# A change to a kernel

A Trainium2 kernel in raw Bass. Each change is traced through the code before it is run; then its result is given, and at the end why.

## The inputs

From the reference program:

~~~python
kernel_name = 'mk_macaron_d1_jaxref_r4_4761e6'
_drawn_inputs = setup_inputs
def setup_inputs(seed: int=0):
    np.random.seed(seed)
    _w = jnp.asarray
    def _L0_attn_setup():
        import jax, jax.numpy as jnp
        import numpy as np
        H = 256
        B_SZ = 4
        L = 512
        key = jax.random.key(seed)
        ks = jax.random.split(key, 7)
        s_in = 1.0 / np.sqrt(H)
        x = jax.random.normal(ks[0], (B_SZ, L, H), dtype=jnp.float32)
        W_proj = jax.random.uniform(ks[1], (4 * H, H), minval=-s_in, maxval=s_in, dtype=jnp.float32)
        W_delta = jax.random.uniform(ks[2], (H, H), minval=-s_in, maxval=s_in, dtype=jnp.float32)
        b_delta = jax.random.uniform(ks[3], (H,), minval=-s_in, maxval=s_in, dtype=jnp.float32)
        A = 0.02 * jax.random.normal(ks[4], (1, 1, H), dtype=jnp.float32)
        Bp = 0.02 * jax.random.normal(ks[5], (1, H, 1), dtype=jnp.float32)
        D = jnp.ones((1,), dtype=jnp.float32)
        return {'x': x, 'W_proj': W_proj, 'A': A, 'Bp': Bp, 'D': D, 'W_delta': W_delta, 'b_delta': b_delta}
    _L0_attn_in = _L0_attn_setup()
    def _L0_ffn_setup():
        import math
        import jax, jax.numpy as jnp
        import numpy as np
        CAPACITY_FACTOR = 1.25
        key = jax.random.key(seed)
        ks = jax.random.split(key, 5)
        B, S, H, F, E = (4, 1024, 256, 256, 32)
        scale_in = 1.0 / math.sqrt(H)
        scale_mid = 1.0 / math.sqrt(F)
        return {'x': jax.random.normal(ks[0], (B, S, H), dtype=jnp.float32), 'w_router': jax.random.normal(ks[1], (H, E), dtype=jnp.float32) * scale_in, 'w_gate': jax.random.normal(ks[2], (E, H, F), dtype=jnp.float32) * scale_in, 'w_up': jax.random.normal(ks[3], (E, H, F), dtype=jnp.float32) * scale_in, 'w_down': jax.random.normal(ks[4], (E, F, H), dtype=jnp.float32) * scale_mid}
    _L0_ffn_in = _L0_ffn_setup()
    _d = {'L0_attn_x': _L0_attn_in['x'], 'L0_attn_W_proj': _L0_attn_in['W_proj'], 'L0_attn_A': _L0_attn_in['A'], 'L0_attn_Bp': _L0_attn_in['Bp'], 'L0_attn_D': _L0_attn_in['D'], 'L0_attn_W_delta': _L0_attn_in['W_delta'], 'L0_attn_b_delta': _L0_attn_in['b_delta'], 'L0_ffn_w_router': _L0_ffn_in['w_router'], 'L0_ffn_w_gate': _L0_ffn_in['w_gate'], 'L0_ffn_w_up': _L0_ffn_in['w_up'], 'L0_ffn_w_down': _L0_ffn_in['w_down']}
    _x0 = _d['L0_attn_x']
    _d['L0_attn_x'] = jax.random.normal(jax.random.fold_in(jax.random.key(seed), 1), (8, 2048, 256), dtype=_x0.dtype)
    del _x0
    return _d
def setup_inputs(seed=0):
    import zlib
    import numpy as np
    out = dict(_drawn_inputs(seed))
    spreads = {}
    factors = {}
    for name, (base, spread) in spreads.items():
        noise = np.random.default_rng([zlib.crc32(name.encode()), seed]).standard_normal(out[name].shape)
        drawn = base * np.exp(spread * noise) if base else spread * noise
        out[name] = jnp.asarray(drawn.astype(out[name].dtype))
    for name, factor in factors.items():
        out[name] = (out[name] * factor).astype(out[name].dtype)
    return out
~~~

## The kernel

This version passes the check below. Parts that the changes do not touch are left out, as marked.

~~~python
from contextlib import ExitStack
import concourse.bass as bass
from concourse import mybir
ALU = mybir.AluOpType
ACT = mybir.ActivationFunctionType
AX = mybir.AxisListType.X
F32 = mybir.dt.float32
F32R = mybir.dt.float32r
BF16 = mybir.dt.bfloat16
U32 = mybir.dt.uint32
P = 128
H = 256
# ... lines 13 to 15 left out
BATCH, SEQ = 8, 2048
T = BATCH * SEQ
NT = T // P
TB = SEQ // P
# ... lines 20 to 22 left out
CH = 2
NC = TB // CH
NU = BATCH * NC
CT = CH * P
EPS = 1e-5
# ... lines 28 to 32 left out
XR = 3
NQ4 = NT // 4
PASSED = {}
def apart(eng):
    eng.sem_inc(PASSED[eng.engine], 1)
class Count:
    def __init__(self, sem, credit=0):
        self.sem, self.credit = sem, credit
    def at(self, n):
        assert n + self.credit >= 1
        return n + self.credit
# ... lines 44 to 47 left out
        self.sem, self.n = sem, 0
# ... lines 49 to 51 left out
def macaron(nc, x, w_proj0, w_delta_t, w_c, w_c_t, w_r_t, a_vec, b_vec, d_vec, b_delta,
            w_router, w_gate, w_up, w_down, c_f32, c_bf16, c_u32, out):
    with ExitStack() as ctx:
# ... lines 55 to 61 left out
        def count(name, credit=0):
            return Count(sem(name), credit)
# ... lines 64 to 91 left out
        class Stream:
            X = sb([P, XR, TB, H], F32, name="x")
            SLOTS = 4 * XR
            loaded = [sem(f"x_in{k}") for k in range(4 * XR)]
            stored = [sem(f"x_out{k}") for k in range(4 * XR)]
# ... lines 97 to 100 left out
            def pair(self, n):
                b = (n + 2 * self.first) // NC % XR
                return self.X[:, b, CH * n % TB:CH * n % TB + CH, :]
            def tile(self, k):
                return self.X[:, (k + 4 * self.first) // TB % XR, k % TB, :]
            def quarter(self, q):
                return self.X[:, (q + self.first) // 4 % XR, 4 * (q % 4):4 * (q % 4) + 4, :]
# ... lines 108 to 115 left out
            def store(self, sp, q, based):
                sp.wait_ge(based.sem, based.at(2 * q + 2))
# ... lines 118 to 121 left out
        class Tail:
            def __init__(self, stack, tag, turn_banks, logit_banks, count_bank, raw_bank, spare_bank, groups, stream, slots):
                self.bt, self.bl, self.bc, self.br = turn_banks, logit_banks, count_bank, raw_bank
                self.banks = [spare_bank if lo else logit_banks[t % len(logit_banks)] for t, lo, hi in CHOICES]
                self.groups, self.stream, self.slots = groups, stream, slots
                self.group_of = [g for g, (lo, hi) in enumerate(groups) for _ in range(lo, hi)]
                s = lambda shape, dt=F32, name="r": sb(shape, dt, stack, name)
                gt = CH * max(hi - lo for lo, hi in groups)
                self.bs = s([P, 2, gt, 6])
                self.mv = s([P, 2, gt, 2])
                self.rb, self.nb, self.ve, self.mn = (s([P, XR, TB]) for _ in range(4))
                self.s1, self.s2 = s([P, XR, TB]), s([P, XR, TB])
                self.xn = s([P, XR, TB, RW], F32, "xn")
                self.xt = s([P, 2, HC, 2 * CH, P])
                self.lt = s([P, 2, P])
                self.d = s([P, TB, E])
                self.cand = s([P, TB, E])
                self.oh = s([P, 2, TB, E], BF16)
                self.small = s([P, 2, 9, TB])
                self.slot = s([P, XR, TB], U32)
                self.carry = s([P, E], BF16)
                self.cr = s([P, E])
                self.stats_in = count(f"{tag}_bn")
# ... lines 145 to 150 stand in the diff
                self.evac = count(f"{tag}_evac", 2)
                self.raw = count(f"{tag}_raw_logits", 2)
                self.kept = count(f"{tag}_raw_kept", 1)
                self.logits = count(f"{tag}_logits", 2)
                self.shifted = count(f"{tag}_shifted", 2)
                self.chosen = count(f"{tag}_chosen")
                self.expd = count(f"{tag}_exp")
                self.ohd = count(f"{tag}_onehot")
                self.cnt = count(f"{tag}_count")
                self.cread = count(f"{tag}_count_read")
                self.carried = count(f"{tag}_carried")
                self.ready = count(f"{tag}_slots", 3)
                self.total = sem(f"{tag}_total")
                self.scattered = [sem(f"{tag}_scattered{k}") for k in range(XR)]
                self.pool_links = Links(sem(f"{tag}_pool"))
                self.post_links = Links(sem(f"{tag}_post"))
            def dve_setup(self, dve):
                self.shifted.grant(dve)
                self.ready.grant(dve)
                dve.memset(self.carry[:], 0.0).then_inc(self.carried.sem, 1)
            def dve_stats(self, dve, n):
                lo = self.groups[self.group_of[n]][0]
                for j in range(CH):
                    ins = dve.bn_stats(self.bs[:, self.group_of[n] % 2, CH * (n - lo) + j, :],
                                       self.stream.tile(CH * n + j))
                ins.then_inc(self.stats_in.sem, 1)
            def dve_aggr(self, dve, g):
                lo, hi = self.groups[g]
                dve.wait_ge(self.rdone.sem, self.rdone.at(g - 1))
                dve.wait_ge(self.stats_in.sem, self.stats_in.at(hi))
                apart(dve)
                for i in range(CH * (hi - lo)):
                    ins = dve.bn_aggr(self.mv[:, g % 2, i, :], self.bs[:, g % 2, i, :])
                ins.then_inc(self.stats.sem, 1)
            def pool_setup(self, pool):
                self.rdone.grant(pool)
            def pool_rstd(self, pool, g):
                lo, hi = self.groups[g]
                t, r, n = lo // NC, lo // NC % XR, CH * (hi - lo)
                k = slice(CH * lo % TB, CH * lo % TB + n)
                if lo % NC == 0:
                    pool.wait_ge(self.ready.sem, self.ready.at(min(t - 2, BATCH - 2)))
                    pool.wait_ge(self.normed.sem, self.normed.at(NC * (t - 2)))
                    pool.wait_ge(self.based.sem, self.based.at(NC * (t - 2)))
                pool.wait_ge(self.stats.sem, self.stats.at(g + 1))
                apart(pool)
                links = self.pool_links
                nc.gpsimd.tensor_scalar(self.ve[:, r, k], self.mv[:, g % 2, 0:n, 1], EPS, None, ALU.add)
                nc.gpsimd.tensor_scalar(self.mn[:, r, k], self.mv[:, g % 2, 0:n, 0], -1.0, None,
                                        ALU.mult).then_inc(links.sem, 1)
                pool.wait_ge(links.sem, links.next())
                apart(pool)
                nc.gpsimd.tensor_tensor(self.rb[:, r, k], self.ve[:, r, k], NHALF[:, 0:n],
                                        ALU.pow).then_inc(links.sem, 1)
                pool.wait_ge(links.sem, links.next())
                apart(pool)
                nc.gpsimd.tensor_tensor(self.nb[:, r, k], self.mn[:, r, k], self.rb[:, r, k],
                                        ALU.mult).then_inc(self.rdone.sem, 1)
                nc.gpsimd.tensor_scalar(self.s1[:, r, k], self.rb[:, r, k], 0.5, 1.0, ALU.mult, ALU.add)
                pool.wait_ge(self.rdone.sem, self.rdone.at(g + 1))
# ... lines 211 to 216 stand in the diff
                pool.wait_ge(self.scaled.sem, self.scaled.at(self.group_of[n] + 1))
                apart(pool)
                for j in range(CH):
                    k = CH * n % TB + j
                    x_t = self.stream.tile(CH * n + j)
                    ins = nc.gpsimd.tensor_scalar(x_t, x_t, self.s1[:, t % XR, k:k + 1], self.s2[:, t % XR, k:k + 1],
                                                  ALU.mult, ALU.add)
                ins.then_inc(self.based.sem, 1)
            def pool_scatter(self, pool, c, u):
                t, lo, hi = CHOICES[c]
                tiles = (lo + 2 * u, lo + 2 * u + 1)
                pool.wait_ge(self.ready.sem, self.ready.at(c + 1))
                apart(pool)
                for k in tiles:
                    nc.gpsimd.indirect_dma_start(
                        out=self.slots, out_offset=bass.IndirectOffsetOnAxis(ap=self.slot[:, t % XR, k:k + 1], axis=0),
                        in_=self.xn[:, t % XR, k, :], in_offset=None, bounds_check=DROP - 1, oob_is_err=False,
                    ).then_inc(self.scattered[t % XR], 16)
            def all_scattered(self, sp):
                for k in range(XR):
                    sp.wait_ge(self.scattered[k], 16 * TB * len(range(k, BATCH, XR)))
            def act_setup(self, act):
                self.evac.grant(act)
                self.kept.grant(act)
                self.normed.grant(act)
            def act_norm(self, act, n):
                t = n // NC
                if n % NC == 0 and t >= XR:
                    act.wait_ge(self.scattered[t % XR], 16 * TB * (t // XR))
                act.wait_ge(self.rdone.sem, self.rdone.at(self.group_of[n] + 1))
                apart(act)
                for j in range(CH):
                    k = CH * n % TB + j
                    ins = act.activation(self.xn[:, t % XR, k, 0:H], self.stream.tile(CH * n + j), ACT.Identity,
                                         bias=self.nb[:, t % XR, k:k + 1], scale=self.rb[:, t % XR, k:k + 1])
                ins.then_inc(self.normed.sem, 1)
            def act_evac(self, act, n):
                p, o = n // 2, n % 2 * CH
                act.wait_ge(self.turned.sem, self.turned.at(n + 1))
                act.wait_ge(self.raw.sem, self.raw.at(p - 1))
                act.copy(self.xt[:, p % 2, :, o:o + CH, :],
                         ps[:, self.bt[n % len(self.bt)], :].rearrange("p (a b c) -> p a b c", a=HC, b=CH)
                         ).then_inc(self.evac.sem, 1)
            def act_keep(self, act, p):
                act.wait_ge(self.raw.sem, self.raw.at(p + 1))
                act.wait_ge(self.logits.sem, self.logits.at(p - 1))
# ... lines 263 to 268 stand in the diff
                for j in range(CH):
                    k = CH * n % TB + j
                    x_t = self.stream.tile(CH * n + j)
                    ins = act.activation(x_t, x_t, ACT.Identity, bias=self.s2[:, t % XR, k:k + 1],
                                         scale=self.s1[:, t % XR, k:k + 1])
                ins.then_inc(self.based.sem, 1)
            def act_exp(self, act, c):
                n = CHOICES[c][2] - CHOICES[c][1]
                act.wait_ge(self.chosen.sem, self.chosen.at(c + 1))
                act.activation(self.d[:, 0:n], self.d[:, 0:n], ACT.Exp).then_inc(self.expd.sem, 1)
            def pe_setup(self, pe):
                self.logits.grant(pe)
                self.raw.grant(pe)
            def pe_turn(self, pe, n):
                pe.wait_ge(self.normed.sem, self.normed.at(n + 1))
                pe.wait_ge(self.evac.sem, self.evac.at(n + 1 - len(self.bt)))
                for j in range(CH):
                    for h in range(HC):
                        o = (h * CH + j) * P
                        ins = pe.transpose(ps[:, self.bt[n % len(self.bt)], o:o + P],
                                           self.xn[:, n // NC % XR, CH * n % TB + j, h * P:(h + 1) * P], IDENT)
# ... lines 290 to 298 left out
            def pe_logits(self, pe, p):
                c = choice_of(2 * p)
                t, lo, hi = CHOICES[c]
                pe.wait_ge(self.kept.sem, self.kept.at(p + 1))
                if 2 * p == NC * t + lo // CH and self.banks[c] in self.banks[:c]:
                    last_use = max(b for b in range(c) if self.banks[b] == self.banks[c])
                    pe.wait_ge(self.shifted.sem, self.shifted.at(last_use + 1))
                o = 2 * p % NC * CH * E
                pe.transpose(ps[:, self.banks[c], o:o + P], self.lt[:, p % 2, :], IDENT).then_inc(self.logits.sem, 1)
            def pe_count(self, pe, c):
                n = CHOICES[c][2] - CHOICES[c][1]
# ... lines 310 to 320 left out
            def pe_total(self, pe):
                pe.wait_ge(self.carried.sem, self.carried.at(len(CHOICES) + 1))
                pe.wait_ge(self.cread.sem, self.cread.at(len(CHOICES)))
                pe.matmul(ps[:, self.bc, 0:E], ONES, self.carry[:], start=True, stop=True).then_inc(self.total, 1)
            def dve_empty(self, dve):
# ... lines 326 to 330 left out
                dve.tensor_scalar(free, free, float(BIG), None, ALU.mult).then_inc(links.sem, 1)
                dve.wait_ge(links.sem, links.next())
                dve.tensor_copy(EMPTY[:], free)
            def post(self, dve, c, step):
                t, lo, hi = CHOICES[c]
                n, tiles = hi - lo, slice(lo, hi)
# ... lines 337 to 340 left out
                mx, rr, se, gt, ci, acc, t1, t2, std = (s[:, k, 0:n] for k in range(9))
                row = self.xn[:, t % XR, tiles]
                if step == 0:
                    dve.wait_ge(self.logits.sem, self.logits.at(NC // 2 * t + hi // CH // 2))
# ... lines 345 to 347 left out
                if step == 1:
                    dve.wait_ge(self.shifted.sem, self.shifted.at(c + 1))
                    dve.scalar_tensor_tensor(cand, d, 0.0, mid(REV, n), ALU.is_ge,
                                             ALU.mult).then_inc(self.chosen.sem, 1)
# ... lines 352 to 355 left out
                if step == 2:
                    dve.tensor_tensor(std, self.ve[:, t % XR, tiles], self.rb[:, t % XR, tiles], ALU.mult)
                    dve.tensor_scalar(row[:, :, R_B], self.mn[:, t % XR, tiles], -1.0, None, ALU.mult)
                    dve.tensor_copy(row[:, :, R_ID].bitcast(U32), TOK[:, TB * t + lo:TB * t + hi])
# ... lines 360 to 362 left out
                    dve.tensor_scalar(row[:, :, R_A], std, 0.5, None, ALU.add)
                    dve.reciprocal(gt, se).then_inc(links.sem, 1)
                    dve.wait_ge(links.sem, links.next())
                if step == 3:
                    dve.wait_ge(self.cnt.sem, self.cnt.at(c + 1))
                    dve.tensor_tensor(cand, oh, ct, ALU.mult).then_inc(self.cread.sem, 1)
# ... lines 369 to 373 left out
                    dve.scalar_tensor_tensor(t1, rr, float(-CAP), ci, ALU.mult, ALU.add).then_inc(links.sem, 1)
                    dve.tensor_tensor(self.carry[:], self.carry[:], self.cr[:], ALU.add).then_inc(self.carried.sem, 1)
                    dve.wait_ge(links.sem, links.next())
                    dve.scalar_tensor_tensor(t2, t1, float(DROP - 1 - BIG), acc, ALU.add, ALU.mult).then_inc(links.sem, 1)
                    dve.scalar_tensor_tensor(row[:, :, R_G], gt, 0.5, acc, ALU.mult, ALU.mult)
                    dve.wait_ge(links.sem, links.next())
                    dve.tensor_scalar(t1, t2, float(BIG), None, ALU.add).then_inc(links.sem, 1)
                    dve.wait_ge(links.sem, links.next())
                    dve.tensor_copy(self.slot[:, t % XR, tiles], t1).then_inc(self.ready.sem, 1)
        WRAW = sb([P, 6, F], name="wraw")
        w_views = [w.rearrange("e (a p) f -> e p a f", p=P) for w in (w_gate, w_up, w_down)]
        w_in = sem("e_w_in")
        WC, WCT = sb([P, HC, H], name="wc"), sb([P, HC, H], name="wct")
        VEC = sb([P, 6, HC], name="vec")
        s_att = sem("p3_w_in")
        def first_weights(sp, e):
            for k, v in enumerate(w_views):
                sp.dma_start(WRAW[:, 2 * k:2 * k + 2, :], v[e % E]).then_inc(w_in, 16)
# ... lines 392 to 399 stand in the diff
            return next(c for c, (t, lo, hi) in enumerate(CHOICES) if NC * t + lo // CH <= n < NC * t + hi // CH)
        def batches(S, at):
            return [t for t in range(BATCH) if NC * t + at == S]
        def route():
            with ExitStack() as st:
                stream = Stream(0, x, x1_rows)
                groups = []
                for t in range(BATCH):
                    w = 2 if t in (0, BATCH - 1) else 4
                    groups += [(NC * t + lo, NC * t + lo + w) for lo in range(0, NC, w)]
                tail = Tail(st, "p1", (0, 1), (2, 3), 4, 6, 7, groups, stream, slots1)
                LEAD, POST, SCATTER, BASE = 4, 11, 15, 3
                s_const = sem("const_in")
                s_w = sem("w_in")
                s_prep, s_prepd = sem("prep"), sem("prep_done")
                WIN = sb([P, 6, H], F32, st, "win")
                DV = sb([P, 1], F32, st, "dv")
# ... lines 417 to 419 left out
                def _(sp):
# ... lines 421 to 436 left out
                    for q in range(NQ4):
                        stream.store(sp, q, tail.based)
                        if q >= 1 and q - 1 + 4 * XR < NQ4:
                            stream.load(sp, q - 1 + 4 * XR)
# ... lines 441 to 448 left out
                def _(pool):
# ... lines 450 to 452 left out
                    for S in range(-LEAD, NU + SCATTER):
                        for g, (lo, hi) in enumerate(groups):
                            if lo - LEAD == S:
# ... lines 456 to 458 left out
                        for u in range(NC):
                            for c in choices(S, SCATTER + u):
                                if 2 * u < CHOICES[c][2] - CHOICES[c][1]:
                                    tail.pool_scatter(pool, c, u)
                @block.scalar
                def _(act):
                    tail.act_setup(act)
                    tail.based.grant(act)
                    for S in range(NU + 14):
                        for c in choices(S, POST + 2):
                            tail.act_exp(act, c)
                        if S < NU:
                            tail.act_norm(act, S)
                        if 0 <= S - 1 < NU:
                            tail.act_evac(act, S - 1)
                        if S % 2 == 1 and 0 <= S - 3 < NU:
                            tail.act_keep(act, (S - 3) // 2)
                        if 0 <= S - BASE < NU:
                            tail.act_base(act, S - BASE)
                @block.vector
                def _(dve):
                    dve.wait_ge(s_const, 64)
                    tail.dve_setup(dve)
                    for S in range(-LEAD, NU + 15):
                        for q in range(4):
                            for c in choices(S, POST + q):
                                tail.post(dve, c, q)
                        for g, (lo, hi) in enumerate(groups):
                            if lo - LEAD == S:
                                for n in range(lo, hi):
                                    if n % 2 == 0:
                                        stream.arrived(dve, n // 2)
                                    tail.dve_stats(dve, n)
                                tail.dve_aggr(dve, g)
                        if S == 2:
                            dve.wait_ge(s_prep, 1)
                            dve.tensor_copy(WT[:], ps[:, 5, :].rearrange("p (a b) -> p a b", a=2)).then_inc(s_prepd, 1)
                            dve.tensor_scalar(WIN[:, 4:6, :], WIN[:, 4:6, :], DV[:, 0:1], None,
                                              ALU.mult).then_inc(s_prepd, 1)
                            dve.wait_ge(s_prepd, 2)
                            dve.tensor_copy(WA[:, 0:2, :], WT[:])
                            dve.tensor_copy(WA[:, 4:6, :], WIN[:, 4:6, :]).then_inc(s_prepd, 1)
                            dve.wait_ge(s_prepd, 3)
                            dve.tensor_tensor(WA[:, 2:4, :], WT[:], WA[:, 0:2, :].bitcast(F32),
                                              ALU.subtract).then_inc(s_prepd, 1)
# ... lines 504 to 507 left out
                def _(pe):
                    pe.wait_ge(s_const, 64)
                    tail.pe_setup(pe)
                    for S in range(NU + 14):
# ... lines 512 to 520 left out
                        if S < NU:
                            tail.pe_turn(pe, S)
                        if S % 2 == 0 and 0 <= S - 2 < NU:
                            tail.pe_raw(pe, (S - 2) // 2)
                        if S % 2 == 0 and 0 <= S - 4 < NU:
# ... lines 526 to 535 left out
        based = count("e_base")
# ... lines 537 to 546 left out
        def experts(turn, slots, rows):
            with ExitStack() as st:
# ... lines 549 to 561 left out
                def _(sp):
# ... lines 563 to 567 left out
                    def slots_in(e):
                        if e >= GR:
                            sp.wait_ge(turned.sem, turned.at(NQ * (e - GR + 1)))
                            sp.wait_ge(based.sem, based.at(e - GR + 1))
# ... lines 572 to 587 left out
                def _(pool):
                    def scatter(e):
                        pool.wait_ge(oidx.sem, oidx.at(e + 1))
                        for q in range(NQ):
                            pool.wait_ge(ysum.sem, ysum.at(NQ * e + q + 1))
                            apart(pool)
# ... lines 594 to 601 left out
                def _(act):
# ... lines 603 to 619 left out
                    def base(e):
# ... lines 621 to 623 left out
                        apart(act)
                        for k in range(ET):
                            ins = act.activation(YS[:, e % YR, k, :], XG[:, e % GR, k, 0:H], ACT.Identity,
                                                 bias=XG[:, e % GR, k, R_B:R_B + 1], scale=XG[:, e % GR, k, R_A:R_A + 1])
                        ins.then_inc(based.sem, 1)
# ... lines 629 to 652 left out
                def _(dve):
# ... lines 654 to 656 left out
                    def split_w(e, k):
                        dve.wait_ge(whi.sem, whi.at(3 * e + k + 1))
                        w = slice(2 * k, 2 * k + 2)
                        dve.tensor_tensor(WS[:, e % 2, 1, w], WRAW[:, w], WS[:, e % 2, 0, w].bitcast(F32),
                                          ALU.subtract).then_inc(wlo.sem, 1)
                    def x_lo(e, q):
                        dve.wait_ge(xhi.sem, xhi.at(NQ * e + q + 1))
                        o = ps[:, q % 2, :].rearrange("p (a b) -> p a b", a=HC)[:, :, 0:widths[q]]
                        s = slice(2 * P * q, 2 * P * q + widths[q])
                        dve.tensor_tensor(XS[:, 1, :, s], o, XS[:, 0, :, s].bitcast(F32),
                                          ALU.subtract).then_inc(xlo.sem, 1)
                    def h_lo(e, m):
                        dve.wait_ge(hhi.sem, hhi.at(4 * e + m + 1))
                        c, f = divmod(m, 2)
                        s = slice(SL * c, SL * c + SL)
                        dve.tensor_tensor(HS[:, 1, f, s], HF[:, m % 2, :], HS[:, 0, f, s].bitcast(F32),
                                          ALU.subtract).then_inc(hlo.sem, 1)
                    def out_index(e):
# ... lines 675 to 677 left out
                        apart(dve)
# ... lines 679 to 683 left out
                    def y_sum(e, q):
                        dve.wait_ge(yd.sem, yd.at(NQ * e + q + 1))
                        if q == 0:
                            dve.wait_ge(based.sem, based.at(e + 1))
                            apart(dve)
                        for j in range(widths[q] // P):
                            k = 2 * q + j
                            ins = dve.scalar_tensor_tensor(
                                YS[:, e % YR, k, :], ps[:, 6 + (NQ * e + q) % 2, j * H:(j + 1) * H],
                                XG[:, e % GR, k, R_G:R_G + 1], YS[:, e % YR, k, :], ALU.mult, ALU.add)
# ... lines 694 to 699 left out
                    for e in range(first, end):
                        more = e + 1 < end
                        for m in range(4):
                            dve.wait_ge(silu.sem, silu.at(4 * e + m + 1))
                            dve.wait_ge(hlo.sem, hlo.at(4 * e + m - 1))
                            dve.tensor_tensor(HF[:, m % 2, :], ps[:, 3 + 2 * (m % 2), 0:SL], SG[:, m % 2, :],
                                              ALU.mult).then_inc(hm.sem, 1)
# ... lines 707 to 776 left out
        def attention():
            with ExitStack() as st:
# ... lines 779 to 781 left out
                groups = [(2 * q, 2 * q + 2) for q in range(NQ4)]
                tail = Tail(st, "p3", (4,), (5,), BC, BC, BG, groups, stream, slots2)
                s = lambda shape, dt=F32, name="a": sb(shape, dt, st, name)
                A1, B1, BD, NBD, ABD = (VEC[:, k, :] for k in range(5))
                RA, NA, VEA, MNA = (s([P, 2, TB]) for _ in range(4))
                BSA, MVA = s([P, 2, 4, 6]), s([P, 2, 4, 2])
                XA = s([P, TB, H + 1])
# ... lines 789 to 797 left out
                stats_in = count("a_bn")
                stats = count("a_stats")
                rstd = count("a_rstd", 2)
                normed = count("a_normed", NC + 1)
# ... lines 802 to 820 left out
                TURN, DELTA, PLUS, RES, NORM, LOGIT = 0, 1, 2, 3, 6, 7
                A_STATS, A_NORM, GRAM = -10, -8, -7
                POST_AT, COUNT_AT, SCATTER_AT, BASE_AT = (15, 16, 17, 19), 19, 20, 7
                FIRST, LAST = A_STATS, NU + 20
                def at(S, lag):
                    return [S - lag] if 0 <= S - lag < NU else []
                @block.sync
                def _(sp):
                    for q in range(4):
                        stream.load(sp, q)
                    for q in range(4, 4 * XR):
                        stream.load(sp, q)
                    for q in range(NQ4):
                        stream.store(sp, q, tail.based)
                        if q >= 1 and q - 1 + 4 * XR < NQ4:
                            stream.load(sp, q - 1 + 4 * XR)
# ... lines 837 to 840 left out
                def _(pool):
                    tail.pool_setup(pool)
                    tail.based.grant(pool)
                    rstd.grant(pool)
                    def a_rstd(p):
                        a, r = p // 4, p // 4 % 2
                        if p % 4 == 0:
                            pool.wait_ge(normed.sem, normed.at(NC * (a - 1)))
                        pool.wait_ge(stats.sem, stats.at(p + 1))
                        apart(pool)
                        k = slice(4 * (p % 4), 4 * (p % 4) + 4)
                        nc.gpsimd.tensor_scalar(VEA[:, r, k], MVA[:, p % 2, :, 1], EPS, None, ALU.add)
                        nc.gpsimd.tensor_scalar(MNA[:, r, k], MVA[:, p % 2, :, 0], -1.0, None,
                                                ALU.mult).then_inc(a_links.sem, 1)
                        pool.wait_ge(a_links.sem, a_links.next())
                        apart(pool)
                        nc.gpsimd.tensor_tensor(RA[:, r, k], VEA[:, r, k], NHALF[:, 0:4],
                                                ALU.pow).then_inc(a_links.sem, 1)
                        pool.wait_ge(a_links.sem, a_links.next())
                        apart(pool)
                        nc.gpsimd.tensor_tensor(NA[:, r, k], MNA[:, r, k], RA[:, r, k],
                                                ALU.mult).then_inc(rstd.sem, 1)
                    for S in range(FIRST, LAST + NC):
                        for n in at(S, A_STATS):
                            if n % 2 == 0:
                                a_rstd(n // 2)
                        for u in range(NC):
                            for c in choices(S, SCATTER_AT + u):
# ... lines 869 to 877 stand in the diff
                    tail.act_setup(act)
                    normed.grant(act)
                    da_done.grant(act)
                    nc.scalar.preload_act_table_set("natural_log_exp_and_others")
                    act.wait_ge(s_att, 80)
                    act.wait_ge(s_set, 2)
                    def a_norm(n):
                        a, c = n // NC, n % NC
                        if a >= 1:
                            act.wait_ge(b_turned.sem, b_turned.at(n - NC + 1))
                        act.wait_ge(rstd.sem, rstd.at(n // 2 + 1))
                        apart(act)
                        for j in range(CH):
                            k = CH * c + j
                            ins = act.activation(XA[:, k, 0:H], stream.tile(CH * n + j), ACT.Identity,
                                                 bias=NA[:, a % 2, k:k + 1], scale=RA[:, a % 2, k:k + 1])
                        ins.then_inc(normed.sem, 1)
# ... lines 895 to 898 left out
                    def softplus(n):
                        act.wait_ge(z_done.sem, z_done.at(n + 1))
                        act.wait_ge(scanned.sem, scanned.at(n - 1))
                        act.wait_ge(da_done.sem, da_done.at(n - 1))
                        for h in range(HC):
                            ins = act.activation(AB[:, n % 2, h, :], ps[:, BZ[n % 2], h * CT:(h + 1) * CT], ACT.Abs,
                                                 bias=BD[:, h:h + 1])
                        ins.then_inc(log_links.sem, 1)
                        act.wait_ge(log_links.sem, log_links.next())
                        act.activation(AB[:, n % 2], AB[:, n % 2], ACT.Exp, scale=-1.0).then_inc(log_links.sem, 1)
                        act.wait_ge(log_links.sem, log_links.next())
                        act.activation(AB[:, n % 2], AB[:, n % 2], ACT.Ln, bias=1.0).then_inc(log_done.sem, 1)
                    def d_a(n):
                        act.wait_ge(softplus_done.sem, softplus_done.at(n + 1))
                        act.wait_ge(residual_done.sem, residual_done.at(n - 1))
                        for h in range(HC):
                            ins = act.activation(YT[:, n % 2, h, :], AB[:, n % 2, h, :], ACT.Exp,
# ... lines 916 to 921 stand in the diff
                            d_a(n)
                        for n in at(S, TURN):
                            x_hi(n)
                        for c in choices(S, POST_AT[1] + 1):
                            tail.act_exp(act, c)
                        for n in at(S, DELTA):
                            softplus(n)
                        for n in at(S, LOGIT):
                            if n % 2 == 1:
                                tail.act_keep(act, n // 2)
                        for n in at(S, NORM):
# ... lines 933 to 938 stand in the diff
                        c.grant(dve)
                    tail.dve_setup(dve)
                    dve.memset(XA[:, :, H:H + 1], 1.0)
                    dve.wait_ge(s_att, 80)
                    dve.tensor_scalar(NBD, BD, -1.0, None, ALU.mult).then_inc(s_set, 1)
                    dve.tensor_tensor(ABD, A1, BD, ALU.mult).then_inc(s_set, 1)
                    dve.wait_ge(s_set, 2)
                    def a_stats(p):
                        stream.arrived(dve, p)
                        for j in range(4):
                            ins = dve.bn_stats(BSA[:, p % 2, j, :], stream.tile(4 * p + j))
                        ins.then_inc(stats_in.sem, 1)
                    def a_aggr(p):
                        dve.wait_ge(rstd.sem, rstd.at(p - 1))
                        dve.wait_ge(stats_in.sem, stats_in.at(p + 1))
                        apart(dve)
                        for j in range(4):
                            ins = dve.bn_aggr(MVA[:, p % 2, j, :], BSA[:, p % 2, j, :])
                        ins.then_inc(stats.sem, 1)
                    def a_sums(a):
                        dve.wait_ge(gram_done.sem, gram_done.at(NC * a + NC))
                        dve.tensor_copy(GS[:], ps[:, BG, 0:NG]).then_inc(gram_read.sem, 1)
                    def a_factors(a):
                        dve.wait_ge(sums_done.sem, sums_done.at(a + 1))
                        dve.wait_ge(residual_done.sem, residual_done.at(NC * (a - 1)) if a >= 1 else 1)
# ... lines 964 to 966 left out
                        for n, (l, r) in enumerate(((WC[:, 0, :], GS[:, 0:H]), (WC[:, 1, 0:P], sums[:, 0:P]),
                                                    (WC[:, 1, P:H], GS[:, H + 1:H + 1 + P]))):
                            o = (0, H, H + P)[n]
                            ins = dve.tensor_tensor_reduce(out=scratch[:, o:o + l.shape[1]], in0=l, in1=r, scale=1.0,
                                                           scalar=0.0, op0=ALU.mult, op1=ALU.add,
# ... lines 972 to 974 left out
                        dve.tensor_tensor(uv[:, 2, 1:2], uv[:, 2, 1:2], uv[:, 3, 0:1], ALU.add).then_inc(f_links.sem, 1)
                        dve.wait_ge(f_links.sem, f_links.next())
                        dve.tensor_tensor(uv[:, 0, :], uv[:, 2, :], B1, ALU.mult)
                        dve.tensor_tensor(uv[:, 1, :], sums[:, P:P + HC], B1, ALU.mult).then_inc(sums_read.sem, 1)
                        dve.wait_ge(sums_read.sem, sums_read.at(a + 1))
                        for n in range(2):
                            for h in range(HC):
                                ins = dve.tensor_scalar(DIAG[:, a % 2, n, h, :], IDENT, uv[:, n, h:h + 1], None, ALU.mult)
# ... lines 983 to 988 left out
                    def softplus(n):
                        dve.wait_ge(log_done.sem, log_done.at(n + 1))
                        for h in range(HC):
                            ins = dve.scalar_tensor_tensor(AB[:, n % 2, h, :], ps[:, BZ[n % 2], h * CT:(h + 1) * CT],
                                                           NBD[:, h:h + 1], AB[:, n % 2, h, :], ALU.max, ALU.add)
                        ins.then_inc(softplus_done.sem, 1)
                    def scan(n):
# ... lines 996 to 998 left out
                        for h in range(HC):
                            start = 0.0 if n % NC == 0 else CC[:, 1 - n % 2, h, CT - 1:CT]
                            ins = dve.tensor_tensor_scan(CC[:, n % 2, h, :], BD[:, h:h + 1].to_broadcast([P, CT]),
                                                         AB[:, n % 2, h, :], start, ALU.add, ALU.add)
                        ins.then_inc(scanned.sem, 1)
                    def x_new(n):
                        dve.wait_ge(residual_done.sem, residual_done.at(n + 1))
                        x_t = stream.pair(n).rearrange("p a b -> p (a b)")
                        dve.tensor_tensor(x_t, x_t, ps[:, BY, :], ALU.add).then_inc(x_added.sem, 1)
                    for S in range(FIRST, LAST):
                        for n in at(S, DELTA):
                            x_lo(n)
                        for a in batches(S, 1):
                            a_sums(a)
                        for a in batches(S, 2):
                            a_factors(a)
                        for n in at(S, PLUS):
                            softplus(n)
                        for c in choices(S, POST_AT[1]):
                            tail.post(dve, c, 1)
                        for n in at(S, A_STATS):
                            if n % 2 == 0:
                                a_stats(n // 2)
                        for n in at(S, PLUS):
                            scan(n)
# ... lines 1024 to 1029 stand in the diff
                            tail.post(dve, c, 2)
                        for c in choices(S, POST_AT[3]):
                            tail.post(dve, c, 3)
                        for n in at(S, RES):
                            dve.wait_ge(x_added.sem, x_added.at(n + 1))
# ... lines 1035 to 1041 stand in the diff
                @block.tensor
                def _(pe):
                    tail.pe_setup(pe)
                    residual_done.grant(pe)
                    pe.wait_ge(s_att, 80)
                    def gram(n):
                        a, c = n // NC, n % NC
                        pe.wait_ge(normed.sem, normed.at(n + 1))
                        if c == 0 and a >= 1:
                            pe.wait_ge(gram_read.sem, gram_read.at(a))
                        for j in range(CH):
                            x_c = XA[:, CH * c + j, :]
                            first = c == 0 and j == 0
                            end = c == NC - 1 and j == CH - 1
                            pe.matmul(ps[:, BG, 0:H + 1], x_c[:, 0:P], x_c, start=first, stop=end,
                                      skip_group_check=True)
                            ins = pe.matmul(ps[:, BG, H + 1:NG], x_c[:, P:H], x_c[:, P:H + 1], start=False, stop=end,
# ... lines 1059 to 1073 left out
                    def turn(n):
                        pe.wait_ge(normed.sem, normed.at(n + 1))
                        pe.wait_ge(x_lo_done.sem, x_lo_done.at(n))
                        for h in range(HC):
                            for j in range(CH):
                                o = h * CT + j * P
                                ins = pe.transpose(ps[:, BX, o:o + P], XA[:, CH * n % TB + j, h * P:(h + 1) * P], IDENT)
# ... lines 1081 to 1091 left out
                    def residual(n):
                        t = n // NC
                        if n % NC == 0:
# ... lines 1095 to 1109 left out
                    for S in range(FIRST, LAST):
                        for c in choices(S, COUNT_AT):
                            pe.wait_ge(sums_read.sem, sums_read.at(min(CHOICES[c][0] + 3, BATCH)))
                            pe.wait_ge(tail.kept.sem, tail.kept.at(min((S - LOGIT - 2) // 2 + 1, NU // 2)))
                            tail.pe_count(pe, c)
                        for n in at(S, RES):
# ... lines 1116 to 1143 left out
def kernel(L0_attn_x, L0_attn_W_proj, L0_attn_A, L0_attn_Bp, L0_attn_D, L0_attn_W_delta, L0_attn_b_delta,
# ... lines 1145 to 1177 left out
    return r.results[0]["out"].reshape(BATCH, SEQ, H)
~~~

## The check

Each version is built for the chip and then run in the instruction-level simulator with its race detector on. The run must end, and the outputs must be finite and agree with the reference within bounds. A version can fail by a data race, a semaphore race, a deadlock, NaN or inf, wrong values, a read of memory that it has not written, or a refusal by the build. The simulator fills memory that was never written with NaN and refuses most reads of bytes that still belong to an earlier tile.

## Change 1, to the kernel above

~~~diff
--- before.py
+++ after.py
@@ -145,6 +145,11 @@
                 self.stats = count(f"{tag}_stats")
                 self.rdone = count(f"{tag}_rstd", 2)
                 self.scaled = count(f"{tag}_scaled")
+                self.own = len(groups) - NC // 2
+                self.aggregated = count(f"{tag}_moments")
+                self.logged = count(f"{tag}_variance_log")
+                self.powered = count(f"{tag}_power")
+                self.ln = s([P, gt])
                 self.normed = count(f"{tag}_normed", 2 * NC + 1)
                 self.based = count(f"{tag}_based", 2 * NC + 1)
                 self.turned = count(f"{tag}_turned")
@@ -211,6 +216,48 @@
                 apart(pool)
                 nc.gpsimd.tensor_scalar(self.s2[:, r, k], self.nb[:, r, k], 0.5, None,
                                         ALU.mult).then_inc(self.scaled.sem, 1)
+            def dve_moments(self, dve, g):
+                lo, hi = self.groups[g]
+                r, n = lo // NC % XR, CH * (hi - lo)
+                k = slice(CH * lo % TB, CH * lo % TB + n)
+                dve.wait_ge(self.rdone.sem, self.rdone.at(g - 1))
+                dve.wait_ge(self.stats_in.sem, self.stats_in.at(hi))
+                apart(dve)
+                for i in range(n):
+                    ins = dve.bn_aggr(self.mv[:, g % 2, i, :], self.bs[:, g % 2, i, :])
+                ins.then_inc(self.aggregated.sem, 1)
+                dve.wait_ge(self.aggregated.sem, self.aggregated.at(g - self.own + 1))
+                dve.tensor_scalar(self.mn[:, r, k], self.mv[:, g % 2, 0:n, 0], -1.0, None, ALU.mult)
+                dve.tensor_scalar(self.ve[:, r, k], self.mv[:, g % 2, 0:n, 1], EPS, None,
+                                  ALU.add).then_inc(self.stats.sem, 1)
+            def act_rstd(self, act, g):
+                lo, hi = self.groups[g]
+                t, r, n = lo // NC, lo // NC % XR, CH * (hi - lo)
+                k = slice(CH * lo % TB, CH * lo % TB + n)
+                if lo % NC == 0:
+                    act.wait_ge(self.ready.sem, self.ready.at(t - 2))
+                act.wait_ge(self.stats.sem, self.stats.at(g + 1))
+                apart(act)
+                act.activation(self.ln[:, 0:n], self.ve[:, r, k], ACT.Ln).then_inc(self.logged.sem, 1)
+                act.wait_ge(self.logged.sem, self.logged.at(g - self.own + 1))
+                act.activation(self.rb[:, r, k], self.ln[:, 0:n], ACT.Exp, scale=-0.5).then_inc(self.powered.sem, 1)
+            def dve_factors(self, dve, g):
+                lo, hi = self.groups[g]
+                t, r, n = lo // NC, lo // NC % XR, CH * (hi - lo)
+                k = slice(CH * lo % TB, CH * lo % TB + n)
+                if lo % NC == 0:
+                    dve.wait_ge(self.normed.sem, self.normed.at(NC * (t - 2)))
+                    dve.wait_ge(self.based.sem, self.based.at(NC * (t - 2)))
+                dve.wait_ge(self.rdone.sem, self.rdone.at(g))
+                dve.wait_ge(self.scaled.sem, self.scaled.at(g))
+                dve.wait_ge(self.powered.sem, self.powered.at(g - self.own + 1))
+                apart(dve)
+                dve.tensor_tensor(self.nb[:, r, k], self.mn[:, r, k], self.rb[:, r, k],
+                                  ALU.mult).then_inc(self.rdone.sem, 1)
+                dve.tensor_scalar(self.s1[:, r, k], self.rb[:, r, k], 0.5, 1.0, ALU.mult, ALU.add)
+                dve.wait_ge(self.rdone.sem, self.rdone.at(g + 1))
+                dve.tensor_scalar(self.s2[:, r, k], self.nb[:, r, k], 0.5, None,
+                                  ALU.mult).then_inc(self.scaled.sem, 1)
             def pool_base(self, pool, n):
                 t = n // NC
                 pool.wait_ge(self.normed.sem, self.normed.at(n + 1))
@@ -263,6 +310,7 @@
                 act.copy(self.lt[:, p % 2, :], ps[:, self.br, 0:P]).then_inc(self.kept.sem, 1)
             def act_base(self, act, n):
                 t = n // NC
+                act.wait_ge(self.based.sem, self.based.at(n))
                 act.wait_ge(self.normed.sem, self.normed.at(n + 1))
                 act.wait_ge(self.scaled.sem, self.scaled.at(self.group_of[n] + 1))
                 apart(act)
@@ -392,8 +440,8 @@
         def fill(sp, k, slots, n):
             rows = slots.rearrange("(n p k) d -> n p (k d)", p=P, k=FR)
             sp.dma_start(rows[n], ZERO[:]).then_inc(filled[k], 16)
-        CHOICES = ([(t, 0, TB) for t in range(BATCH - 2)]
-                   + [(t, lo, lo + TB // 2) for t in range(BATCH - 2, BATCH) for lo in (0, TB // 2)])
+        CHOICES = ([(t, 0, TB) for t in range(BATCH - 2)] + [(BATCH - 2, 0, TB // 2), (BATCH - 2, TB // 2, TB)]
+                   + [(BATCH - 1, 0, TB // 2), (BATCH - 1, TB // 2, 3 * TB // 4), (BATCH - 1, 3 * TB // 4, TB)])
         def choices(S, at):
             return [c for c, (t, lo, hi) in enumerate(CHOICES) if NC * t + at - (TB - hi) // CH == S]
         def choice_of(n):
@@ -869,9 +917,10 @@
                                 if 2 * u < CHOICES[c][2] - CHOICES[c][1]:
                                     tail.pool_scatter(pool, c, u)
                         for n in at(S, BASE_AT):
-                            tail.pool_base(pool, n)
+                            if n < NU - NC:
+                                tail.pool_base(pool, n)
                         for n in at(S, RES + 1):
-                            if n % 2 == 1:
+                            if n % 2 == 1 and n // 2 < tail.own:
                                 tail.pool_rstd(pool, n // 2)
                 @block.scalar
                 def _(act):
@@ -916,6 +965,9 @@
                                                  bias=ABD[:, h:h + 1], scale=A1[:, h:h + 1])
                         ins.then_inc(da_done.sem, 1)
                     for S in range(FIRST, LAST):
+                        for n in at(S, RES + 1):
+                            if n % 2 == 1 and n // 2 >= tail.own:
+                                tail.act_rstd(act, n // 2)
                         for n in at(S, NORM):
                             tail.act_norm(act, n)
                         for n in at(S, PLUS):
@@ -933,6 +985,8 @@
                             tail.act_evac(act, n)
                         for n in at(S, A_NORM):
                             a_norm(n)
+                    for n in range(NU - NC, NU):
+                        tail.act_base(act, n)
                 @block.vector
                 def _(dve):
                     for c in (sums_read, x_lo_done, softplus_done, scanned, x_added):
@@ -1024,6 +1078,9 @@
                         for n in at(S, A_STATS):
                             if n % 2 == 0:
                                 a_aggr(n // 2)
+                        for n in at(S, RES + 1):
+                            if n % 2 == 1 and n // 2 >= tail.own:
+                                tail.dve_factors(dve, n // 2)
                         for n in at(S, RES):
                             x_new(n)
                         for c in choices(S, POST_AT[2]):
@@ -1035,7 +1092,10 @@
                             apart(dve)
                             tail.dve_stats(dve, n)
                             if n % 2 == 1:
-                                tail.dve_aggr(dve, n // 2)
+                                if n // 2 < tail.own:
+                                    tail.dve_aggr(dve, n // 2)
+                                else:
+                                    tail.dve_moments(dve, n // 2)
                         for c in choices(S, POST_AT[0]):
                             tail.post(dve, c, 0)
                     tail.dve_empty(dve)
~~~

### Trace

1. Hunks in order.
 - Tail.__init__: `own`, counters `aggregated`, `logged`, `powered`, buffer `ln` [P, gt].
 - New `dve_moments`, `act_rstd`, `dve_factors`: touch `mv`, `mn`, `ve`, `ln`, `rb`, `nb`, `s1`, `s2`; sems `stats`, `rdone`, `scaled`.
 - `act_base`: an added wait on `based`, also used by `route`.
 - `CHOICES`: the last batch goes from two pieces to three; touches logit banks, `d`, `cand`, `oh`, `small`, and every `choices(S, at)` loop in both phases.
 - Attention Pool: `pool_base` only for n < NU - NC, `pool_rstd` only for g < own.
 - Attention ACT: `act_rstd` at the head of an iteration, `act_base` for 56..63 after the loop.
 - Attention DVE: `dve_factors` before `x_new`; `dve_moments` in place of `dve_aggr` for late groups.

2. Constants: NC = 8, NU = 64, TB = 16. Attention has NQ4 = 32 groups of two units, so own = 28 and groups 28..31 are exactly batch 7 (n = 56..63). In `route`, own = 20 - 4 = 16 but nothing uses it there. `ln` costs at most 32 bytes per partition; `gt` is set before the line.

3. Is `rdone` or `scaled` incremented by two unordered engines? Pool increments for g = 0..27, DVE for 28..31. `dve_factors` first waits `rdone.at(g)` and `scaled.at(g)`, so DVE's first increment follows Pool's last. `stats` is incremented by DVE only. The private counts run from 1 with `g - self.own + 1`. Closed by those two waits.

4. Who writes what `act_rstd` and `dve_factors` read? At g = 28, S = 60, DVE aggregates `mv`, waits `aggregated.at(1)`, then writes `mn` and `ve`, the latter incrementing `stats` to 29. At S = 61 ACT waits `stats.at(29)`, does Ln into `ln`, waits `logged`, does Exp with scale -0.5 into `rb`. DVE waits `powered.at(1)` and makes `nb`, `s1`, `s2`. The set "natural_log_exp_and_others" holds both functions, as the Trainium skill says under ScalarE: Activation LUTs. An error in `rb` scales a row evenly, so the expert ranking is kept.

5. Slot reuse: batch 7 sits in slot 1, last used by batch 4. `rb` is guarded by `ready.at(5)`; `nb`, `s1`, `s2` by `normed.at(40)` and `based.at(40)`; `ve`/`mn` by DVE's own waits on its later increments plus `rdone.at(27)`. `mv` of g - 2 is guarded by `rdone.at(g - 1)`. Closed.

6. Can the new DVE-on-ACT wait close a cycle? DVE S = 61 needs the head of ACT S = 61, which needs ACT S = 60 and DVE's end of S = 60. ACT S = 60 ends with `act_keep` (p = 26) and `act_evac(54)`, waiting on PE. Printed DVE sources that PE needs by then lie at S at most 60. `act_norm(56)` at S = 62 needs `rdone` of g = 28 from DVE S = 61. No cycle in the printed lines; parts of the PE loop are left out.

7. `act_base`: `based.at(n)` at n = 56 is met by Pool's n = 55, so the increments are ordered. In `route`, n = 0 asks for the credit of 17, granted by ACT before the loop; later trips wait on ACT's own previous increment. SP's stores wait `based.at(2q + 2)` and merely run later. Closed.

8. `CHOICES` now: c0..c5 whole batches, c6 = (6,0,8), c7 = (6,8,16), c8 = (7,0,8), c9 = (7,8,12), c10 = (7,12,16). Logits: c9 is p = 30, c10 is p = 31. Step 0 waits `logits.at(28 + 12//2//2)` = at(31) for c9 and at(32) for c10. Both use the spare bank: c9 waits `shifted.at(8)`, c10 `shifted.at(10)`. Scatter count for batch 7: 4 + 2 + 2 trips of two tiles = 16. Counts close.

9. The pieces now stand two units apart instead of four. Does the single `self.d` survive that in attention? c8 steps at S = 67, 68, 69, 71; c9 at 69, 70, 71, 73; c10 at 71, 72, 73, 75. The DVE loop runs POST_AT[1], [2], [3], then [0]. At S = 69, c8 step 2 precedes c9 step 0; at S = 71, c8 step 3 precedes c10 step 0. `d` is released in time there.

10. The same question in `route`, POST = 11: c8 steps at S = 56 + 11 - 4 = 63, 64, 65, 66; c9 at 65, 66, 67, 68; c10 at 67, 68, 69, 70. The loop is `for q in range(4): for c in choices(S, POST + q): tail.post(dve, c, q)`, so step 0 comes first. At S = 65 DVE issues post(c9, 0) and only then post(c8, 2). With the old list, the next piece's step 0 came at S = 67, after all four steps of c8.

11. Does step 0 write `d`? Its body is left out, but step 1 waits `self.shifted` and at once reads `d` in `scalar_tensor_tensor(cand, d, 0.0, ...)`; step 0 is where the logits are awaited and shifted. `act_exp` uses `self.d[:, 0:n]` for every choice, so c8 owns `d[:, 0:8]` and c9 `d[:, 0:4]`: the same bytes.

12. Is c9's write ordered after ACT's Exp of c8? `act_exp(c8)` runs on ACT at S = 56 + 13 - 4 = 65, waits only `chosen.at(9)` (DVE, S = 64), and rewrites `d[:, 0:8]` in place. DVE's printed wait before c9's write is `logits.at(31)`. That comes from PE's p = 30, which waits `kept.at(31)`; ACT's keep of p = 30 is at S = 63, two iterations before that Exp. Its bank wait, `shifted.at(8)`, belongs to c7. Neither implies that the Exp finished, and the Trainium skill's Architecture page says engines synchronize only through semaphores. The unseen three lines could hold a wait on `expd`, but the old spacing needed none.

13. Were such a wait present, c8's step 2 would still come after c9's overwrite, and its exponential sum would take c9's shifted logits in four of eight tiles, making `gt` wrong. c9/c10 at S = 67 repeat the pattern. The spacing fails on either reading.

14. Forecast: the rstd handover holds. The three-piece last batch in `route` makes DVE overwrite `d` while ACT's Exp of the previous piece is unordered with it. A data race is expected first; wrong gate values rank second.

Verdict before the run: it fails with a data race (chance of passing: 5 in 100).

### Result

The version failed with a data race.

~~~text
RaceCondition: Single-core race (core 0)
WRITE(r_77) without proper synchronization with prior op WRITE(r_77) which is Activation instruction #356, but this WRITE is only synchronized with Activation instructions through #353.
Prior Instruction I-1979 : ACT Activation wait:S[p1_chosen_100]>=9 out=[dt.float32@r_77_set:[[512, 128], [1, 256]]] in=[dt.float32@r_77_set:[[512, 128], [1, 256]], 0, 1, 0] func=ActivationFunctionType.Exp  update:S[p1_exp_101]++1
Current Instruction I-2655 : DVE TensorTensor wait:S[p1_post_112]>=67 out=[dt.float32@r_77_set:[[512, 128], [1, 128]]] in=[dt.float32@ps_set+3840:[[4096, 128], [1, 128]], dt.float32@r_80_set+144:[[288, 128], [1, 4], [0, 32]]] op=AluOpType.subtract  update:S[p1_shifted_99]++1
~~~

## Trying a fix

Steps 10 to 13 found it: r_77 is `d`, Activation #356 is the Exp of c8 (`p1_chosen` >= 9), and the DVE subtract from ps+3840, four tiles wide, is step 0 of c9. Running `route`'s later steps first restores the order for both overlapping pairs.

~~~diff
--- before.py
+++ after.py
@@ -529,5 +529,5 @@
                     tail.dve_setup(dve)
                     for S in range(-LEAD, NU + 15):
-                        for q in range(4):
+                        for q in (3, 2, 1, 0):
                             for c in choices(S, POST + q):
                                 tail.post(dve, c, q)
~~~

At S = 65 and 67 the older piece's step 2, which likely waits on `expd`, now precedes the younger piece's step 0; at 66 and 68 step 3 precedes step 1. No count or buffer changes. Step 3's wait on `cnt` now comes before step 1, but `shifted.at(10)`, which PE's p = 31 needs, comes from S = 65, so no cycle appears. The unproven risk is the attention handover, which the first race hid. Chance of passing: 80 in 100.

The patched version passed the check.

The run confirms that the reordered loop passes in the simulator, attention's rstd handover included; it was not run on a chip. The patch cures the fault and keeps all of change 1. The younger piece's step 1 now sits behind the older piece's `cnt` wait. At S = 65 and 67 only the older piece's step 2 was moved ahead of the younger piece's step 0, so the pass shows that step 2 orders the Exp before what follows; the line that does so, likely a wait on `expd`, is left out. Attention's printed order already releases `d` first.

## Why change 1 failed

The rule comes from the message: two writes to the same bytes from different engines need a synchronization between them. Before the change, pieces of `route` stood at least four units apart, so all four steps of one piece were issued before step 0 of the next, whatever the order of `q`.

A chip could be harmed too: nothing makes DVE's write wait for the Exp. Even with the write ordered, the older piece's step 2, which yields `gt`, would likely sum the newer piece's logits in four of eight tiles (not run).

The trace in hindsight. The forecast was right, and steps 10 to 12 decided it; they hold. Step 11 inferred from left-out lines that step 0 writes `d`; the message settles that. Step 12 left open an unseen wait on the Exp; the message shows that no such wait ordered this write. Step 13, the wrong gate sum, rests on left-out lines of step 2; the patched version issues step 2 first and avoids that order. Step 6 left part of the PE loop open; the patched version's pass shows no deadlock there in the simulator.

To carry over. When a change shortens the spacing between pieces that share one buffer, list which steps of the older piece are issued in or after the trip of the newer piece's first write. Check that every use by the older piece, reads and writes on other engines included, is ordered before that write.
